# A change to a kernel

A Trainium2 kernel in raw Bass. Each change is traced through the code before it is run; then its result is given, and at the end why.

## The inputs

From the reference program:

~~~python
kernel_name = 'mk_adj_preln_d1_adj_r2_1d6a3f'
_drawn_inputs = setup_inputs
def setup_inputs(seed: int=0):
    np.random.seed(seed)
    _w = jnp.asarray
    def _rec_inputs():
        import jax
        import jax.numpy as jnp
        _gk = jax.random.key(seed)
        x = 0.0002141 + 1 * jax.random.normal(jax.random.fold_in(_gk, 1), (8192, 64), jnp.float32)
        _a = jax.random.bernoulli(jax.random.fold_in(_gk, 2), 0.000976562, (8192, 8192))
        _a = jnp.logical_or(_a, jnp.eye(8192, dtype=bool))
        _af = _a.astype(jnp.float32)
        _af = _af * jax.random.uniform(jax.random.fold_in(_gk, 3), (8192, 8192), jnp.float32, 0.05, 1)
        adj = _af
        return (x, adj)
    x, adj = _rec_inputs()
    def _L0_gnn_setup():
        import jax, jax.numpy as jnp
        import numpy as np
        N = 6144
        D_IN = 64
        D_OUT = 64
        BN_EPS = 1e-05
        LEAKY_SLOPE = 0.01
        def _normalize_adj(A):
            n = A.shape[0]
            idx = jnp.arange(n)
            A = A.at[idx, idx].add(1.0)
            d = jax.lax.rsqrt(A.sum(axis=1))
            return d[:, None] * A * d[None, :]
        key = jax.random.key(seed)
        k_h, k_w, k_b, k_a = jax.random.split(key, 4)
        H = jax.random.normal(k_h, (N, D_IN), dtype=jnp.float32)
        W = jax.random.normal(k_w, (D_IN, D_OUT), dtype=jnp.float32) * (1.0 / np.sqrt(D_IN))
        b = jax.random.normal(k_b, (D_OUT,), dtype=jnp.float32) * 0.01
        gamma = jnp.ones((D_OUT,), dtype=jnp.float32)
        beta = jnp.zeros((D_OUT,), dtype=jnp.float32)
        A = jax.random.uniform(k_a, (N, N), dtype=jnp.float32)
        return {'H': H, 'W': W, 'b': b, 'gamma': gamma, 'beta': beta, 'A': A}
    _L0_gnn_all = _L0_gnn_setup()
    _L0_gnn_in = {k: v for k, v in _L0_gnn_all.items() if k in ('W', 'b', 'gamma', 'beta')}
    del _L0_gnn_all
    return {'x': x, 'adj': adj, 'L0_gnn_W': _L0_gnn_in['W'], 'L0_gnn_b': _L0_gnn_in['b'], 'L0_gnn_gamma': _L0_gnn_in['gamma'], 'L0_gnn_beta': _L0_gnn_in['beta']}
def setup_inputs(seed=0):
    import zlib
    import numpy as np
    out = dict(_drawn_inputs(seed))
    spreads = {'L0_gnn_gamma': (1.0, 0.2), 'L0_gnn_beta': (0.0, 0.1)}
    factors = {'L0_gnn_b': 22.399}
    for name, (base, spread) in spreads.items():
        noise = np.random.default_rng([zlib.crc32(name.encode()), seed]).standard_normal(out[name].shape)
        drawn = base * np.exp(spread * noise) if base else spread * noise
        out[name] = jnp.asarray(drawn.astype(out[name].dtype))
    for name, factor in factors.items():
        out[name] = (out[name] * factor).astype(out[name].dtype)
    return out
~~~

## The kernel

This version passes the check below. Lines that stand in the diff are not repeated here, as marked.

~~~python
from contextlib import ExitStack
import concourse.bass as bass
from concourse import mybir
P = 128
N = 8192
F = 64
# ... lines 7 to 108 stand in the diff
    out_t = out.rearrange("(n p) f -> p n f", p=P)
    NB = N // P
    with ExitStack() as ctx:
        def sb(name, shape, dt=fp32):
            return ctx.enter_context(nc.sbuf_tensor(name, shape, dt))
        def sem(name):
# ... lines 115 to 121 stand in the diff
        lo = sb("lo", [P, RB, TS], fp32r)
        ysplit = sb("ysplit", [P, 2, RB, 2 * F], fp32r)
        closed = sb("closed", [P, TS])
        cst = sb("cst", [P, 2 * P + F])
        ident, half, fold = cst[:, 0:P], cst[:, P:2 * P], cst[:, 2 * P:2 * P + F]
        w2 = sb("w2", [P, 2 * F])
        bias = sb("bias", [P, F])
        gam, bet = sb("gam", [P, 1]), sb("bet", [P, 1])
        junk = sb("junk", [P, RB, TS], bf16)
        rowsum = sb("rowsum", [P, 2, RB, G])
        deg = sb("deg", [P, G, RB])
# ... lines 133 to 155 stand in the diff
        sums_v, sums_a = sem("sums_v"), sem("sums_a")
        diag_ready = sem("diag_ready")
        tp_ready, hi_ready, lo_ready = sem("tp_ready"), sem("hi_ready"), sem("lo_ready")
        used = sem("used")
        y_hi, y_lo = sem("y_hi"), sem("y_lo")
        chain_done = sem("chain_done")
        evacuated, folded, combined = sem("evacuated"), sem("folded"), sem("combined")
        scaled, z_tp, z_stat, z_copied = sem("scaled"), sem("z_tp"), sem("z_stat"), sem("z_copied")
        deg_ready, dinv_ready, y_ready = sem("deg_ready"), sem("dinv_ready"), sem("y_ready")
        v_step, p_step = sem("v_step"), sem("p_step")
        power_set = sem("power_set")
        xc_ready, sq_ready, var_ready, rstd_ready = sem("xc_ready"), sem("sq_ready"), sem("var_ready"), sem("rstd_ready")
        h_ready, ht_tp, ht_ready, x_mm, x_ready = sem("h_ready"), sem("ht_tp"), sem("ht_ready"), sem("x_mm"), sem("x_ready")
        xl_in = sem("xl_in")
        mv_ready, mean_mm, q_ready, var_mm, bnv_ready, bnr_ready, ab_ready = (
# ... lines 171 to 177 stand in the diff
        block = ctx.enter_context(nc.Block())
        @block.sync
        def _(sp):
# ... lines 181 to 197 stand in the diff
                sp.dma_start(out_t[:, CB * t:CB * (t + 1), :],
                             tail_o[:, CB * F * t:CB * F * (t + 1)]).then_inc(out_st, 16)
            sp.wait_ge(out_st, 16 * CH)
        @block.gpsimd
        def _(pool):
            nc.gpsimd.memset(power[:], -0.5).then_inc(power_set, 1)
            pool.wait_ge(power_set, 1)
            seen_groups = [0]
            def scale_group(g):
                pool.wait_ge(deg_ready, g + 1)
                nc.gpsimd.tensor_tensor(dinv[:, g], deg[:, g], power[:, 0:RB], ALU.pow).then_inc(dinv_ready, 1)
                pool.wait_ge(dinv_ready, g + 1)
                pool.wait_ge(x_ready, g // 2 + 1)
                rows = y[:, RB * g:RB * (g + 1), :]
                nc.gpsimd.tensor_tensor(rows, rows, dinv[:, g].unsqueeze(2).to_broadcast([P, RB, F]),
                                        ALU.mult).then_inc(y_ready, 1)
                pool.wait_ge(y_ready, g + 1)
            for n, step in enumerate(steps):
                u = step["use"]
                if u is not None:
                    m, c = u["m"], u["c"]
                    if c == u["g"]:
                        scale_group(c)
                    if m >= 2:
                        pool.wait_ge(used, RB * (m - 1))
                    rows = y[:, RB * c:RB * (c + 1), :]
                    s = ysplit[:, m % 2]
                    nc.gpsimd.tensor_copy(s[:, :, 0:F], rows).then_inc(y_hi, 1)
                    pool.wait_ge(y_hi, m + 1)
                    nc.gpsimd.tensor_tensor(s[:, :, F:2 * F], rows, s[:, :, 0:F].bitcast(fp32),
                                            ALU.subtract).then_inc(y_lo, 1)
                t = prologue(n, 1)
                if t is not None:
                    pool.wait_ge(var_ready, t + 1)
                    nc.gpsimd.tensor_tensor(rstd[:], var[:], power[:], ALU.pow).then_inc(rstd_ready, 1)
            pool.wait_ge(bnv_ready, 1)
            nc.gpsimd.tensor_tensor(fin[:, 3:4], fin[:, 2:3], power[:, 0:1], ALU.pow).then_inc(bnr_ready, 1)
        @block.tensor
        def _(pe):
# ... lines 237 to 243 stand in the diff
                if m >= 1:
# ... lines 245 to 265 stand in the diff
                        pe.wait_ge(combined, k)
                    else:
                        pe.wait_ge(ht_ready, CH)
                    for r in range(RB):
# ... lines 270 to 281 stand in the diff
                    last.then_inc(z_tp, 1)
            pe.wait_ge(const_in, 16)
            u_done = 0
            for n, step in enumerate(steps):
                t = prologue(n, 2)
                if t is not None:
                    pe.wait_ge(h_ready, t + 1)
                    for r in range(RB):
                        last = nc.tensor.transpose(m0[:, P * r:P * (r + 1)],
                                                   xc[:, 2 * r:2 * r + 2, :].rearrange("p b f -> p (b f)"), ident)
                    last.then_inc(ht_tp, 1)
                t = prologue(n, 3)
                if t is not None:
                    if t == 0:
                        pe.wait_ge(w_in, 32)
                    pe.wait_ge(ht_ready, t + 1)
                    if t >= 1:
                        pe.wait_ge(x_ready, t)
                    for r in range(RB):
                        last = nc.tensor.matmul(m1[:, P * r:P * (r + 1)], h_t[:, P * r:P * (r + 1)], w2[:],
                                                start=True, stop=True)
                    last.then_inc(x_mm, 1)
                u = step["use"]
                if u is None:
                    continue
                for j in range(RB):
                    transposes(u, j)
# ... lines 309 to 321 stand in the diff
            pe.wait_ge(q_ready, 1)
            nc.tensor.matmul(m0[:, 0:1], half, fin[:, 1:2], start=True, stop=True).then_inc(var_mm, 1)
            for t in range(CH):
                pe.wait_ge(act_done, t + 1)
                if t >= RB:
                    pe.wait_ge(out_ready, t - RB + 1)
                for r in range(RB):
                    at = CB * F * t + P * r
                    last = nc.tensor.transpose(tp[t % RB][:, P * r:P * (r + 1)], z[:, at:at + P], ident)
                last.then_inc(out_tp, 1)
        @block.scalar
        def _(act):
            act.dma_start(cst[:], consts).then_inc(const_in, 16)
            act.wait_ge(w_zero, 1)
            act.dma_start(w2[0:F, 0:F], w).then_inc(w_in, 16)
            act.dma_start(w2[F:P, F:P], w).then_inc(w_in, 16)
            act.dma_start(bias[:], b.unsqueeze(0).to_broadcast([P, F])).then_inc(small_in, 16)
# ... lines 339 to 358 stand in the diff
                    m = u["m"]
                    for j in range(RB):
                        act.wait_ge(tp_ready, RB * m + j + 1)
# ... lines 362 to 376 stand in the diff
                if t is not None:
                    act.wait_ge(xc_ready, t + 1)
                    nc.scalar.activation(sq, xc, ACT.Square).then_inc(sq_ready, 1)
                t = prologue(n, 2)
                if t is not None:
                    act.wait_ge(ht_tp, t + 1)
                    if t >= 1:
# ... lines 384 to 394 stand in the diff
                nc.scalar.activation(part, part, ACT.Identity, bias=fin[:, 6:7],
                                     scale=fin[:, 5:6]).then_inc(affine, 1)
        @block.vector
        def _(dve):
            nc.vector.memset(w2[:], 0.0).then_inc(w_zero, 1)
            own = [0]
            def link(ins):
# ... lines 402 to 430 stand in the diff
                u = step["use"]
                if u is not None:
                    m = u["m"]
                    for j in range(RB):
                        dve.wait_ge(hi_ready, RB * m + j + 1)
                        if m >= 1:
                            dve.wait_ge(used, RB * (m - 1) + j + 1)
# ... lines 438 to 446 stand in the diff
                    for r in range(RB):
                        at = diag[:, r, P * r:P * (r + 1)]
                        last = nc.vector.tensor_tensor(at, at, ident, ALU.add)
# ... lines 450 to 457 stand in the diff
                    xs = z[:, CB * F * t:CB * F * (t + 1)].rearrange("p (b f) -> p b f", f=F)
                    if t == 0:
                        dve.wait_ge(x_in, 16)
                        dve.wait_ge(const_in, 16)
                        dve.wait_ge(small_in, 80)
                    else:
                        dve.wait_ge(ht_tp, t)
                    link(nc.vector.tensor_reduce(mean[:].unsqueeze(2), xs, AX.X, ALU.add))
                    link(nc.vector.tensor_scalar(mean[:], mean[:], 1.0 / F, None, ALU.mult))
                    nc.vector.tensor_tensor(xc, xs, mean[:].unsqueeze(2).to_broadcast([P, CB, F]),
                                            ALU.subtract).then_inc(xc_ready, 1)
                t = prologue(n, 1)
                if t is not None:
                    dve.wait_ge(sq_ready, t + 1)
                    link(nc.vector.tensor_reduce(var[:].unsqueeze(2), sq, AX.X, ALU.add))
                    nc.vector.tensor_scalar(var[:], var[:], 1.0 / F, LN_EPS, ALU.mult, ALU.add).then_inc(var_ready, 1)
                t = prologue(n, 2)
                if t is not None:
                    dve.wait_ge(rstd_ready, t + 1)
                    link(nc.vector.tensor_scalar(xc, xc, 0.0, None, ALU.max))
                    nc.vector.tensor_tensor(xc, xc, rstd[:].unsqueeze(2).to_broadcast([P, CB, F]),
                                            ALU.mult).then_inc(h_ready, 1)
                t = prologue(n, 3)
                if t is not None:
                    dve.wait_ge(x_mm, t + 1)
                    nc.vector.tensor_tensor(y[:, CB * t:CB * (t + 1), :],
# ... lines 484 to 494 stand in the diff
            dve.wait_ge(mv_ready, 1)
            link(nc.vector.tensor_copy(fin[:, 4:5], m1[:, 0:1]))
            link(nc.vector.tensor_tensor(fin[:, 0:1], mv[:, 0:1], fin[:, 4:5], ALU.subtract))
            link(nc.vector.tensor_tensor(fin[:, 1:2], fin[:, 0:1], fin[:, 0:1], ALU.mult))
            nc.vector.tensor_tensor(fin[:, 1:2], fin[:, 1:2], mv[:, 1:2], ALU.add).then_inc(q_ready, 1)
            dve.wait_ge(var_mm, 1)
            nc.vector.tensor_scalar(fin[:, 2:3], m0[:, 0:1], BN_EPS, None, ALU.add).then_inc(bnv_ready, 1)
            dve.wait_ge(bnr_ready, 1)
            link(nc.vector.tensor_tensor(fin[:, 5:6], fin[:, 3:4], gam[:], ALU.mult))
            link(nc.vector.tensor_tensor(fin[:, 7:8], fin[:, 4:5], fin[:, 5:6], ALU.mult))
            nc.vector.tensor_tensor(fin[:, 6:7], bet[:], fin[:, 7:8], ALU.subtract).then_inc(ab_ready, 1)
            def leaky(t):
                dve.wait_ge(affine, t + 1)
                part = z[:, CB * F * t:CB * F * (t + 1)]
                nc.vector.scalar_tensor_tensor(part, part, SLOPE, part, ALU.mult, ALU.max).then_inc(act_done, 1)
            leaky(0)
            dve.wait_ge(xl_in, 16)
            for t in range(CH):
                if t + 1 < CH:
                    leaky(t + 1)
                dve.wait_ge(out_tp, t + 1)
                span = slice(CB * F * t, CB * F * (t + 1))
                nc.vector.tensor_tensor(tail_o[:, span], tp[t % RB][:], tail_x[:, span],
                                        ALU.add).then_inc(out_ready, 1)
def kernel(x, adj, L0_gnn_W, L0_gnn_b, L0_gnn_gamma, L0_gnn_beta):
    import numpy as np
    import concourse.bacc as bacc
    from concourse.bass_utils import run_bass_kernel_spmd
    eye = np.eye(P, dtype=np.float32)
    same = np.tile(np.eye(F, dtype=np.float32), (2, 1))
    consts = np.concatenate([eye, 0.5 * np.tile(same, (1, 2)), same], axis=1)
    arrays = {"x": x, "adj": adj, "w": L0_gnn_W, "b": L0_gnn_b, "gamma": L0_gnn_gamma, "beta": L0_gnn_beta,
              "consts": consts}
    arrays = {f"{k}_dram": np.ascontiguousarray(v) for k, v in arrays.items()}
    nc = bacc.Bacc("TRN2", target_bir_lowering=False, num_devices=1)
    args = [nc.dram_tensor(k, v.shape, mybir.dt.from_np(v.dtype), kind="ExternalInput").ap()
            for k, v in arrays.items()]
    out = nc.dram_tensor("out_dram", (N, F), mybir.dt.float32, kind="ExternalOutput").ap()
    layer_kernel(nc, *args, out)
    return run_bass_kernel_spmd(nc, [arrays], core_ids=[0]).results[0]["out_dram"]
~~~

## The check

Each version is built for the chip and then run in the instruction-level simulator with its race detector on. The run must end, and the outputs must be finite and agree with the reference within bounds. A version can fail by a data race, a semaphore race, a deadlock, NaN or inf, wrong values, a read of memory that it has not written, or a refusal by the build. The simulator fills memory that was never written with NaN and refuses most reads of bytes that still belong to an earlier tile. The race detector takes semaphore waits and drains, with what follows from them, as order. Queue order serves between TensorE's matmuls and transposes, except in the row-tile case below; on another engine it does not order a compute instruction's write after an earlier compute instruction's read, whatever the distance. It also counts as data races, when nothing orders them, two engines on one PSUM bank and 32-partition quadrant, reads included; two matmuls from different row tiles of one tiling mode into one bank and quadrant; and two Pool instructions in which different Q7 cores both read or both write the same 16 partitions, the cores being counted from each operand's start partition. A wait on an engine's compute instruction covers its earlier compute instructions. Most reads of SBUF or PSUM bytes last written under another tensor's name are refused, padding included.

## Change 1, to the kernel above

~~~diff
--- before.py
+++ after.py
@@ -7,102 +7,133 @@
 TS = 512
 G = N // TS
 RB = TS // P
-RING = 4
+RING = 5
 LAG = 3
-KEEP_FROM = (10, 13)
+BAND = 3
+N_KEEP = (BAND + 1) * BAND
+EARLY = {8: (0, 1), 9: (2, 3)}
+EARLY_TO = 8
+LAST_ROWS = (0, 12, 1, 13, 2, 14, 3, 4, 5, 6, 7, 8, 9, 10, 11)
 CH = 8
 CB = N // P // CH
 LN_EPS = 1e-5
 BN_EPS = 1e-5
 SLOPE = 0.01
 def make_schedule():
+    steps, uses, loads, chains = [], [], [], []
+    count = dict(ring=0, v=0, a=0)
+    arrived = {}
     kept = {}
+    busy = dict(v=0.0, a=0.0)
+    def load(g, c, again=False):
+        if c == g:
+            place = ("diag", 0)
+        elif not again and 0 < c - g <= BAND:
+            place = ("keep", (g % (BAND + 1)) * BAND + c - g - 1)
+        else:
+            place = ("ring", count["ring"] % RING)
+            count["ring"] += 1
+        arrived[place] = arrived.get(place, 0) + 1
+        loads.append(dict(g=g, c=c, place=place, nth=arrived[place], sum=None, use=None))
+        if place[0] != "ring":
+            kept[(g, c)] = loads[-1]
+        return loads[-1]
+    def new_chain(acc):
+        chains.append(dict(acc=acc, uses=[]))
+        return chains[-1]
+    def add_use(ld, chain):
+        u = dict(g=ld["g"], c=ld["c"], chain=chain, load=ld, m=len(uses))
+        uses.append(u)
+        chain["uses"].append(u)
+        ld["use"] = u
+        busy["v"] += 2.4
+        busy["a"] += 1.9
+        return u
+    def summed(ld):
+        now = 2.9 * len(loads)
+        for e in busy:
+            busy[e] = max(busy[e], now - 10)
+        by = "v" if ld["c"] == ld["g"] or busy["v"] + 2.2 <= busy["a"] + 2.45 else "a"
+        busy[by] += 2.2 if by == "v" else 2.45
+        count[by] += 1
+        ld["sum"] = (by, count[by])
+    row_chain = {}
     for g in range(G):
-        for c in range(g + 1, G):
-            if (g, c) >= KEEP_FROM:
-                kept[(g, c)] = len(kept)
-    steps, uses = [], []
-    def use(g, c, chain, src, load):
-        uses.append(dict(g=g, c=c, chain=chain, src=src, load=load, m=len(uses)))
-        return uses[-1]
-    loads = []
-    ring_at = [0]
-    arrived = {}
-    def load(g, c):
-        if c == g:
-            target = ("diag", 0)
-        elif (g, c) in kept:
-            target = ("keep", kept[(g, c)])
-        else:
-            target = ("ring", ring_at[0] % RING)
-            ring_at[0] += 1
-        arrived[target] = arrived.get(target, 0) + 1
-        loads.append(dict(g=g, c=c, target=target, nth=arrived[target]))
-        return loads[-1]
-    diag_load = {}
-    keep_load = {}
-    sums = {"v": 0, "a": 0}
-    for g in range(G):
-        pairs = min(g, G - 1 - g)
+        row_chain[g] = new_chain(g % 2)
+        lower, upper = list(range(g)), list(range(g + 1 + BAND, G)) + list(range(g + 1, min(g + 1 + BAND, G)))
         order = []
-        for i in range(pairs):
-            order += [(i, "a"), (g + 1 + i, "v")]
-        rest = range(2 * g + 1, G) if g < G / 2 else range(pairs, g)
-        order += [(c, "va"[n % 2]) for n, c in enumerate(rest)]
-        lowers = 0
-        for c, by in order:
+        while lower or upper:
+            if len(lower) * (G - 1 - g) >= len(upper) * g and lower:
+                order.append(lower.pop(0))
+            else:
+                order.append(upper.pop(0))
+        extra = []
+        if g >= 1:
+            extra.append((g - 1, g - 1, False, row_chain[g - 1]))
+        if g >= BAND + 1:
+            chain = new_chain((g - 1) % 2)
+            r = g - 1 - BAND
+            extra += [(r, c, False, chain) for c in range(r + 1, r + 1 + BAND)]
+        for r in EARLY.get(g, ()):
+            chain = new_chain((g - 1) % 2)
+            extra += [(r, c, True, chain) for c in range(r + 1 + BAND, EARLY_TO)]
+        first = min(2, g - 1)
+        gap = max(1, (G - 1 - first) // (len(extra) + 1))
+        lowers = since = 0
+        def do_extra():
+            r, c, again, chain = extra.pop(0)
+            ld = load(r, c, True) if again else kept[(r, c)]
+            steps.append(dict(kind="use", g=r, c=c, load=ld, use=add_use(ld, chain)))
+        for c in order:
+            started = lowers > first or (lowers == first and c < g)
+            if extra and started and (since % gap == 0 or c == g - 1 and extra[0][0:2] == (g - 1, g - 1)):
+                do_extra()
+            since += started
             ld = load(g, c)
-            sums[by] += 1
-            step = dict(kind="tile", g=g, c=c, load=ld, by=by, nth=sums[by], use=None)
-            ld["sum"] = (by, sums[by])
-            if (g, c) in kept:
-                keep_load[(g, c)] = ld
-            steps.append(step)
+            u = None
             if c < g:
-                if lowers == min(2, g - 1):
-                    dl = diag_load[g - 1]
-                    dl["use"] = use(g - 1, g - 1, g - 1, ("diag", 0), dl)
-                    steps.insert(-1, dict(kind="use", g=g - 1, c=g - 1, load=dl, use=dl["use"]))
-                step["use"] = use(g, c, g, ld["target"], ld)
-                ld["use"] = step["use"]
+                u = add_use(ld, row_chain[g])
                 lowers += 1
+            summed(ld)
+            steps.append(dict(kind="tile", g=g, c=c, load=ld, use=u))
+        while extra:
+            do_extra()
         ld = load(g, g)
-        diag_load[g] = ld
-        sums["v"] += 1
-        ld["sum"] = ("v", sums["v"])
-        steps.append(dict(kind="diag", g=g, c=g, load=ld, by="v", nth=sums["v"], use=None))
-    chain = G
-    for g in (0, 14, 1, 13, 2, 12, 3, 11, 4, 10, 5, 6, 7, 8, 9):
-        for n, c in enumerate(range(g + 1, G)):
-            ld = keep_load[(g, c)] if (g, c) in kept else load(g, c)
-            u = use(g, c, chain, ld["target"], ld)
-            ld["use"] = u
-            steps.append(dict(kind="use", g=g, c=c, load=ld, use=u))
-            if g == 0 and n == 1:
-                dl = diag_load[G - 1]
-                u = use(G - 1, G - 1, G - 1, ("diag", 0), dl)
-                dl["use"] = u
-                steps.append(dict(kind="use", g=G - 1, c=G - 1, load=dl, use=u))
-        chain += 1
-    chains = {}
-    for u in uses:
-        chains.setdefault(u["chain"], []).append(u)
-    closes = sorted(chains.values(), key=lambda us: us[-1]["m"])
-    for k, us in enumerate(closes):
-        for u in us:
-            u["first"] = u is us[0]
-            u["last"] = u is us[-1]
-            u["acc"] = u["chain"] % 2
-            u["ends"] = k
-    return steps, uses, loads, [us[-1] for us in closes], len(kept)
+        summed(ld)
+        steps.append(dict(kind="diag", g=g, c=g, load=ld, use=None, sums_a=count["a"]))
+    acc = 0
+    for n, g in enumerate(LAST_ROWS):
+        chain = new_chain(acc)
+        acc = 1 - acc
+        start = (EARLY_TO if g < EARLY_TO - BAND - 1 else g + 1 + BAND) if g < G - 1 - BAND else g + 1
+        for i, c in enumerate(range(start, G)):
+            if n == 0 and i == 2:
+                ld = kept[(G - 1, G - 1)]
+                steps.append(dict(kind="use", g=G - 1, c=G - 1, load=ld, use=add_use(ld, row_chain[G - 1])))
+            ld = kept[(g, c)] if c - g <= BAND else load(g, c, True)
+            steps.append(dict(kind="use", g=g, c=c, load=ld, use=add_use(ld, chain)))
+    chains.sort(key=lambda ch: ch["uses"][-1]["m"])
+    rows = [ch["uses"][0]["g"] for ch in chains]
+    finals = 0
+    for k, ch in enumerate(chains):
+        ch["k"], ch["g"] = k, rows[k]
+        ch["opens"] = rows[k] not in rows[:k]
+        ch["final"] = finals if rows[k] not in rows[k + 1:] else None
+        finals += ch["final"] is not None
+        begins = ch["uses"][0]["m"]
+        before = [o["k"] for o in chains[:k] if o["acc"] == ch["acc"]]
+        assert all(chains[o]["uses"][-1]["m"] < begins for o in before)
+        ch["after"] = max(before, default=None)
+    assert finals == G and len(uses) == G * G
+    return steps, uses, loads, chains
 def layer_kernel(nc, x, adj, w, b, gamma, beta, consts, out):
     fp32, fp32r, bf16 = mybir.dt.float32, mybir.dt.float32r, mybir.dt.bfloat16
     ACT, ALU, AX = mybir.ActivationFunctionType, mybir.AluOpType, mybir.AxisListType
-    steps, uses, loads, closing, n_keep = make_schedule()
+    steps, uses, loads, chains = make_schedule()
     close_at = {}
-    for k, u in enumerate(closing):
+    for ch in chains:
         for stage in range(1, 4):
-            close_at.setdefault(u["m"] + stage, []).append((stage, k))
+            close_at.setdefault(ch["uses"][-1]["m"] + stage, []).append((stage, ch))
     n_uses = len(uses)
     adj_t = adj.rearrange("(g r p) (c k) -> g c p r k", p=P, r=RB, k=TS)
     x_t = x.rearrange("(n p) f -> p n f", p=P)
@@ -115,7 +146,7 @@
             return ctx.enter_context(nc.semaphore(name))
         ring = sb("ring", [P, RING, RB, TS])
         diag = sb("diag", [P, RB, TS])
-        keep = sb("keep", [P, n_keep, RB, TS])
+        keep = sb("keep", [P, N_KEEP, RB, TS])
         y = sb("y", [P, NB, F])
         z = sb("z", [P, NB * F])
         hi = sb("hi", [P, RB, TS], fp32r)
@@ -133,23 +164,23 @@
         dinv = sb("dinv", [P, G, RB])
         power = sb("power", [P, CB])
         mean, var, rstd = sb("mean", [P, CB]), sb("var", [P, CB]), sb("rstd", [P, CB])
-        xc = keep[:, n_keep - 1, 0].rearrange("p (b f) -> p b f", f=F)
-        sq = keep[:, n_keep - 1, 1].rearrange("p (b f) -> p b f", f=F)
+        xc = keep[:, N_KEEP - 1, 0].rearrange("p (b f) -> p b f", f=F)
+        sq = keep[:, N_KEEP - 1, 1].rearrange("p (b f) -> p b f", f=F)
         stats = sb("stats", [P, G, 6])
         mv = sb("mv", [P, 2])
         fin = sb("fin", [P, 8])
         tail_x = keep[:, 0:2].rearrange("p a r k -> p (a r k)")
         tail_o = keep[:, 2:4].rearrange("p a r k -> p (a r k)")
-        h_t = keep[:, n_keep - 1, 2]
+        h_t = keep[:, N_KEEP - 1, 2]
         tp = [ctx.enter_context(nc.psum_tensor(f"tp{j}", [P, TS], fp32)) for j in range(RB)]
         acc = [ctx.enter_context(nc.psum_tensor(f"acc{j}", [P, TS], fp32)) for j in range(2)]
         m0 = ctx.enter_context(nc.psum_tensor("m0", [P, TS], fp32))
         m1 = ctx.enter_context(nc.psum_tensor("m1", [P, TS], fp32))
-        def tile(target):
-            kind, n = target
+        def tile(place):
+            kind, n = place
             return diag[:] if kind == "diag" else (ring if kind == "ring" else keep)[:, n]
         ring_in = [sem(f"ring_in{s}") for s in range(RING)]
-        keep_in = [sem(f"keep_in{s}") for s in range(n_keep)]
+        keep_in = [sem(f"keep_in{s}") for s in range(N_KEEP)]
         diag_in = sem("diag_in")
         x_in, small_in, const_in, w_in = sem("x_in"), sem("small_in"), sem("const_in"), sem("w_in")
         w_zero = sem("w_zero")
@@ -171,7 +202,7 @@
             sem(n) for n in ("mv_ready", "mean_mm", "q_ready", "var_mm", "bnv_ready", "bnr_ready", "ab_ready"))
         affine, act_done, out_tp, out_ready, out_st = sem("affine"), sem("act_done"), sem("out_tp"), sem("out_ready"), sem("out_st")
         def wait_load(eng, ld):
-            kind, n = ld["target"]
+            kind, n = ld["place"]
             eng.wait_ge(diag_in if kind == "diag" else (ring_in if kind == "ring" else keep_in)[n], 16 * ld["nth"])
         def prologue(n, stage):
             return n // 4 if n < 4 * CH and n % 4 == stage else None
@@ -181,17 +212,17 @@
             sp.dma_start(z[:], x_t).then_inc(x_in, 16)
             last = {}
             for ld in loads:
-                before = last.get(ld["target"])
+                before = last.get(ld["place"])
                 if before is not None:
-                    if "sum" in before and before["target"][0] != "diag":
+                    if before["sum"]:
                         sp.wait_ge(sums_v if before["sum"][0] == "v" else sums_a, before["sum"][1])
-                    if "use" in before:
+                    if before["use"]:
                         sp.wait_ge(tp_ready, RB * (before["use"]["m"] + 1))
-                kind, n = ld["target"]
+                kind, n = ld["place"]
                 s = diag_in if kind == "diag" else (ring_in if kind == "ring" else keep_in)[n]
-                sp.dma_start(tile(ld["target"]), adj_t[ld["g"], ld["c"]]).then_inc(s, 16)
-                last[ld["target"]] = ld
-            sp.wait_ge(tp_ready, RB * (1 + max(u["m"] for u in uses if u["src"][0] == "keep")))
+                sp.dma_start(tile(ld["place"]), adj_t[ld["g"], ld["c"]]).then_inc(s, 16)
+                last[ld["place"]] = ld
+            sp.wait_ge(tp_ready, RB * (1 + max(u["m"] for u in uses if u["load"]["place"][0] == "keep")))
             sp.dma_start(tail_x, x_t).then_inc(xl_in, 16)
             for t in range(CH):
                 sp.wait_ge(out_ready, t + 1)
@@ -237,7 +268,7 @@
             def transposes(u, j):
                 m = u["m"]
                 if j == 0:
-                    if u["src"][0] == "diag":
+                    if u["load"]["place"][0] == "diag":
                         pe.wait_ge(diag_ready, u["g"] + 1)
                     else:
                         wait_load(pe, u["load"])
@@ -245,21 +276,24 @@
                     pe.wait_ge(lo_ready, RB * (m - 1) + j + 1)
                 for r in range(RB):
                     last = nc.tensor.transpose(tp[j][:, P * r:P * (r + 1)],
-                                               tile(u["src"])[:, r, P * j:P * (j + 1)], ident)
+                                               tile(u["load"]["place"])[:, r, P * j:P * (j + 1)], ident)
                 last.then_inc(tp_ready, 1)
             def products(u, j):
-                m = u["m"]
+                m, ch = u["m"], u["chain"]
+                first, last = u is ch["uses"][0], u is ch["uses"][-1]
+                bank = acc[ch["acc"]][:]
                 if j == 0:
                     pe.wait_ge(y_lo, m + 1)
-                    if u["first"] and u["chain"] >= 2:
-                        pe.wait_ge(evacuated, [v["chain"] for v in closing].index(u["chain"] - 2) + 1)
+                    if first and ch["after"] is not None:
+                        pe.wait_ge(evacuated, ch["after"] + 1)
                 pe.wait_ge(hi_ready, RB * m + j + 1)
-                nc.tensor.matmul(acc[u["acc"]][:], ysplit[:, m % 2, j, :], hi[:, j, :],
-                                 start=u["first"] and j == 0, stop=False)
+                nc.tensor.matmul(bank, ysplit[:, m % 2, j, :], hi[:, j, :],
+                                 start=first and j == 0, stop=False)
                 pe.wait_ge(lo_ready, RB * m + j + 1)
-                nc.tensor.matmul(acc[u["acc"]][:], ysplit[:, m % 2, j, :], lo[:, j, :],
-                                 start=False, stop=u["last"] and j == RB - 1).then_inc(used, 1)
-            def close(stage, k):
+                nc.tensor.matmul(bank, ysplit[:, m % 2, j, :], lo[:, j, :],
+                                 start=False, stop=last and j == RB - 1).then_inc(used, 1)
+            def close(stage, ch):
+                k, g, f = ch["k"], ch["g"], ch["final"]
                 if stage == 2:
                     pe.wait_ge(evacuated, k + 1)
                     if k >= 1:
@@ -270,12 +304,10 @@
                         last = nc.tensor.matmul(m0[:, F * r:F * (r + 1)], closed[:, P * r:P * (r + 1)], fold,
                                                 start=True, stop=True)
                     last.then_inc(folded, 1)
-                if stage == 3 and k >= G - 1:
-                    f = k - (G - 1)
+                if stage == 3 and f is not None:
                     pe.wait_ge(scaled, f + 1)
                     if f >= 1:
                         pe.wait_ge(z_copied, f)
-                    g = closing[k]["g"]
                     for r in range(2):
                         last = nc.tensor.transpose(m1[:, P * r:P * (r + 1)],
                                                    z[:, 2 * P * g + P * r:2 * P * g + P * (r + 1)], ident)
@@ -309,13 +341,13 @@
                     v = RB * u["m"] + j - LAG
                     if v >= 0:
                         products(uses[v // RB], v % RB)
-                for stage, k in close_at.get(u["m"], ()):
-                    close(stage, k)
+                for stage, ch in close_at.get(u["m"], ()):
+                    close(stage, ch)
             for v in range(RB * n_uses - LAG, RB * n_uses):
                 products(uses[v // RB], v % RB)
             for m in range(n_uses, n_uses + 3):
-                for stage, k in close_at.get(m, ()):
-                    close(stage, k)
+                for stage, ch in close_at.get(m, ()):
+                    close(stage, ch)
             pe.wait_ge(mv_ready, 1)
             pe.wait_ge(z_copied, G)
             nc.tensor.matmul(m1[:, 0:1], half, mv[:, 0:1], start=True, stop=True).then_inc(mean_mm, 1)
@@ -339,20 +371,17 @@
             for s, v in ((gam, gamma), (bet, beta)):
                 for half_at in (0, F):
                     act.dma_start(s[half_at:half_at + F, :], v.unsqueeze(1)).then_inc(small_in, 16)
-            def close(stage, k):
+            def close(stage, ch):
+                k, g, f = ch["k"], ch["g"], ch["final"]
                 if stage == 1:
-                    act.wait_ge(chain_done_value(k)[0], chain_done_value(k)[1])
+                    act.wait_ge(used, RB * (ch["uses"][-1]["m"] + 1))
                     if k >= 1:
                         act.wait_ge(folded, k)
-                    nc.scalar.activation(closed[:], acc[closing[k]["acc"]][:], ACT.Copy).then_inc(evacuated, 1)
-                if stage == 3 and k >= G - 1:
-                    f = k - (G - 1)
-                    g = closing[k]["g"]
+                    nc.scalar.activation(closed[:], acc[ch["acc"]][:], ACT.Copy).then_inc(evacuated, 1)
+                if stage == 3 and f is not None:
                     act.wait_ge(z_stat, f + 1)
                     nc.scalar.activation(z[:, 2 * P * g:2 * P * (g + 1)], m1[:, 0:2 * P],
                                          ACT.Copy).then_inc(z_copied, 1)
-            def chain_done_value(k):
-                return used, RB * (closing[k]["m"] + 1)
             for n, step in enumerate(steps):
                 u = step["use"]
                 if u is not None:
@@ -362,15 +391,16 @@
                         if m >= 1:
                             act.wait_ge(used, RB * (m - 1) + j + 1)
                         nc.scalar.activation(hi[:, j, :], tp[j][:], ACT.Copy).then_inc(hi_ready, 1)
-                if step["kind"] == "tile" and step["by"] == "a":
+                if step["kind"] == "tile" and step["load"]["sum"][0] == "a":
                     wait_load(act, step["load"])
                     g, c = step["g"], step["c"]
                     if g >= 2:
                         act.wait_ge(deg_ready, g - 1)
-                    if step["nth"] > 1:
-                        act.wait_ge(sums_a, step["nth"] - 1)
+                    nth = step["load"]["sum"][1]
+                    if nth > 1:
+                        act.wait_ge(sums_a, nth - 1)
                     for r in range(RB):
-                        last = nc.scalar.activation(junk[:, r, :], tile(step["load"]["target"])[:, r, :], ACT.Copy,
+                        last = nc.scalar.activation(junk[:, r, :], tile(step["load"]["place"])[:, r, :], ACT.Copy,
                                                     accum_out=rowsum[:, g % 2, r, c:c + 1])
                     last.then_inc(sums_a, 1)
                 t = prologue(n, 0)
@@ -384,11 +414,11 @@
                         act.wait_ge(x_mm, t)
                     nc.scalar.activation(h_t, m0[:], ACT.Copy).then_inc(ht_ready, 1)
                 if u is not None:
-                    for stage, k in close_at.get(u["m"], ()):
-                        close(stage, k)
+                    for stage, ch in close_at.get(u["m"], ()):
+                        close(stage, ch)
             for m in range(n_uses, n_uses + 3):
-                for stage, k in close_at.get(m, ()):
-                    close(stage, k)
+                for stage, ch in close_at.get(m, ()):
+                    close(stage, ch)
             act.wait_ge(ab_ready, 1)
             for t in range(CH):
                 part = z[:, CB * F * t:CB * F * (t + 1)]
@@ -402,29 +432,24 @@
                 own[0] += 1
                 ins.then_inc(v_step, 1)
                 dve.wait_ge(v_step, own[0])
-            def close(stage, k):
-                g = closing[k]["g"]
+            def close(stage, ch):
+                k, g, f = ch["k"], ch["g"], ch["final"]
                 zg = z[:, 2 * P * g:2 * P * (g + 1)]
                 if stage == 2:
                     dve.wait_ge(folded, k + 1)
-                    if k < G - 1:
-                        nc.vector.tensor_copy(zg, m0[:, 0:2 * P]).then_inc(combined, 1)
+                    rows = zg.rearrange("p (r f) -> p r f", f=F)
+                    new = m0[:, 0:2 * P].rearrange("p (r f) -> p r f", f=F)
+                    if ch["opens"]:
+                        ins = nc.vector.tensor_copy(zg, m0[:, 0:2 * P])
                     else:
-                        f = k - (G - 1)
-                        rows = zg.rearrange("p (r f) -> p r f", f=F)
-                        new = m0[:, 0:2 * P].rearrange("p (r f) -> p r f", f=F)
-                        by = dinv[:, g].unsqueeze(2).to_broadcast([P, RB, F])
-                        if k > G - 1:
-                            nc.vector.tensor_tensor(rows, new, rows, ALU.add).then_inc(combined, 1)
-                            dve.wait_ge(combined, k + 1)
-                            nc.vector.tensor_tensor(rows, rows, by, ALU.mult).then_inc(scaled, 1)
-                        else:
-                            dve.wait_ge(dinv_ready, G)
-                            link(nc.vector.tensor_tensor(rows, new, by, ALU.mult))
-                            dve.sem_inc(combined, 1)
-                            dve.sem_inc(scaled, 1)
-                if stage == 3 and k >= G - 1:
-                    f = k - (G - 1)
+                        ins = nc.vector.tensor_tensor(rows, new, rows, ALU.add)
+                    ins.then_inc(combined, 1)
+                    if f is not None:
+                        dve.wait_ge(combined, k + 1)
+                        dve.wait_ge(dinv_ready, g + 1)
+                        nc.vector.tensor_tensor(rows, rows, dinv[:, g].unsqueeze(2).to_broadcast([P, RB, F]),
+                                                ALU.mult).then_inc(scaled, 1)
+                if stage == 3 and f is not None:
                     dve.wait_ge(z_tp, f + 1)
                     nc.vector.bn_stats(stats[:, f, :], m1[:, 0:2 * P]).then_inc(z_stat, 1)
             for n, step in enumerate(steps):
@@ -438,9 +463,9 @@
                         nc.vector.tensor_tensor(lo[:, j, :], tp[j][:], hi[:, j, :].bitcast(fp32),
                                                 ALU.subtract).then_inc(lo_ready, 1)
                 g, c = step["g"], step["c"]
-                if step["kind"] == "tile" and step["by"] == "v":
+                if step["kind"] == "tile" and step["load"]["sum"][0] == "v":
                     wait_load(dve, step["load"])
-                    nc.vector.tensor_reduce(rowsum[:, g % 2, :, c:c + 1], tile(step["load"]["target"]),
+                    nc.vector.tensor_reduce(rowsum[:, g % 2, :, c:c + 1], tile(step["load"]["place"]),
                                             AX.X, ALU.add).then_inc(sums_v, 1)
                 if step["kind"] == "diag":
                     wait_load(dve, step["load"])
@@ -450,8 +475,8 @@
                     last.then_inc(diag_ready, 1)
                     dve.wait_ge(diag_ready, g + 1)
                     nc.vector.tensor_reduce(rowsum[:, g % 2, :, c:c + 1], diag[:], AX.X, ALU.add).then_inc(sums_v, 1)
-                    dve.wait_ge(sums_v, step["nth"])
-                    dve.wait_ge(sums_a, max(s["nth"] for s in steps[:n] if s["kind"] == "tile" and s["by"] == "a"))
+                    dve.wait_ge(sums_v, step["load"]["sum"][1])
+                    dve.wait_ge(sums_a, step["sums_a"])
                     nc.vector.tensor_reduce(deg[:, g].unsqueeze(2), rowsum[:, g % 2], AX.X, ALU.add).then_inc(deg_ready, 1)
                 t = prologue(n, 0)
                 if t is not None:
@@ -484,11 +509,11 @@
                                             m1[:].rearrange("p (b f) -> p b f", f=F),
                                             bias[:].unsqueeze(1).to_broadcast([P, CB, F]), ALU.add).then_inc(x_ready, 1)
                 if u is not None:
-                    for stage, k in close_at.get(u["m"], ()):
-                        close(stage, k)
+                    for stage, ch in close_at.get(u["m"], ()):
+                        close(stage, ch)
             for m in range(n_uses, n_uses + 3):
-                for stage, k in close_at.get(m, ()):
-                    close(stage, k)
+                for stage, ch in close_at.get(m, ()):
+                    close(stage, ch)
             dve.wait_ge(z_stat, G)
             nc.vector.bn_aggr(mv[:], stats[:].rearrange("p g s -> p (g s)")).then_inc(mv_ready, 1)
             dve.wait_ge(mean_mm, 1)
~~~

### Trace

1. Hunks in order.
- Constants: `RING` 4→5, `BAND = 3`, `N_KEEP = 12`, early rows, `LAST_ROWS`.
- `make_schedule`: new order of loads, uses, sums and chains. Keep slots are now reused by `(g % (BAND + 1)) * BAND + c - g - 1`.
- `keep` has 12 slots, and `xc`, `sq`, `h_t` alias slot 11.
- SP: waits on the previous occupant's `sum` and `use`.
- PE: operand tile by `place`; `first`, `last` and `after` come from the chain; stage 3 is gated by `final`.
- ACT: stage 1 waits on `used`; sums use `nth`.
- DVE: stage 2 copies or adds into `z`, then scales when final; sums use `sums_a`.

2. Space. Old `KEEP_FROM = (10, 13)` keeps 3+4+3+2+1 = 13 tiles, plus ring 4 and diag 1, which is 18. The new count is 12+5+1 = 18 tiles of 4·512·4 = 8192 bytes per partition. Growth is nil, so this closes.

3. Does a load overwrite `xc`/`sq`/`h_t` while the prologue uses them? Slot 11 first belongs to (3,6), since 3%4=3 and c-g=3. The prologue covers steps 0 to 31. Row 0 takes steps 0–15, row 1 17 steps and row 2 17 steps, so row 3 starts at step 50 and (3,6) is near its end. SP issues in order, and the ring loads before it in row 3 wait for sums of occupants about five ring loads back, so after step 31. A DVE sum there follows `dve.wait_ge(x_mm, t + 1)` for t = 7, which covers PE's reads of `h_t` and `xc` and ACT's writes. This closes.

4. Is `y` scaled before use? Row g puts (g-1,g-1) first in `extra`, issued at lower c = min(2, g-1), before (g,g-1). Kept extras of row g use c = g-3..g-1, after it. Early extras have c ≤ 7 in rows 8 and 9. In the last part (15,15) goes in at i = 2 of row 0, whose columns start at 8, so c = 15 follows. The Pool `scale_group` order 0..15 holds.

5. Accumulator banks. Extras of row g use bank (g-1)%2, after chain g-1 ends in that bank, and the lowers of row g use the other. `pe.wait_ge(evacuated, ch["after"] + 1)` guards reuse.
Could a short chain lock PE? ACT's stage 1 of chain k waits `folded` k, which PE gives two uses after chain k-1 ends. In row 9 the uses run (5,8), (9,4), (2,6), (2,7), (9,5), (3,7), (9,6). Chain 2 ends two uses before chain 3's only use, and the next chain in that bank starts in row 10. In row 8, (4,7) is followed at once by (0,4), but the chain before it ended five uses earlier. No lock there.

6. Keep slot reuse. SP does, per load, `if before["use"]: sp.wait_ge(tp_ready, RB * (before["use"]["m"] + 1))`. The slot of (g, c) last held (g-4, c-4), whose use is an extra of row g itself (`r = g - 1 - BAND`). Is that use reachable before the load? It depends on the order in row g, so the rows are run by hand.
Row 4: L=4, U=11, gap = 13//5 = 2. Columns 8..15 come first in `upper`, then 5, 6, 7. Lower 2 goes with U=5 left, with extra (3,3) there. Counting `since`, (0,1) comes at 2, load (4,5) at 3, (0,2) at 4, load (4,6) at 5, (0,3) at 6 with load (4,7) after it. Each use precedes its load.
Row 10: `upper` is 14, 15, 11, 12, 13. Lower 2 starts the extras. (6,7) comes at 2 and load (10,11) at 4. Good.

7. Row 11: `upper` is 15, 12, 13, 14. Order: 44≥44 gives 0; 40<44 gives 15; 40≥33 gives 1; 36≥33 gives 2, with (10,10) before it; 32<33 gives 12 at `since` 1. Load (11,12) goes to slot 9, whose occupant (7,8) is used at `since` 2, after it in the list. Is that fatal? SP needs the transposes of (7,8). The use before it is (11,2), whose load is already issued, and (7,8) is resident. PE holds no sums, and the hi/lo work of (11,2) stands before the sum of (11,12) on ACT and DVE. PE therefore reaches the fourth `tp_ready` of (7,8), and SP goes on. This row survives.

8. Row 12: `upper` is `range(16, 16)`, empty, then 13, 14, 15. L=12, U=3, and the test is `len(lower) * 3 >= len(upper) * 12`. 36≥36 gives column 0. Then 33≥36 is false, so the second load of the row is (12,13).
`0 < c - g <= BAND` holds, so its place is ("keep", 0·3+0) = slot 0. The occupants of slot 0 are (0,1), (4,5), (8,9). `before` is (8,9), whose use is an extra of row 12 (r = 8).
Extras start only at `lowers == first` with first = 2, so before column 2 at the earliest. The first extra is (11,11), and (8,9) comes two started steps later.

9. Who can raise `tp_ready` to RB·(m(8,9)+1)? PE takes uses in m order: (12,0), (12,1), (11,11), (12,2), and others before (8,9). Use (12,1) begins with `wait_load(pe, u["load"])`. Its load comes after (12,13) in `loads`, and the only issuer is SP's loop `for ld in loads`, which stands at the wait for (8,9). PE waits for SP's DMA and SP waits for PE's transposes.
Can an older count meet PE's wait? `16 * ld["nth"]` asks for the arrival of exactly that load on its ring slot, so no. The cycle has no timing in it.
ACT or DVE also stops, at the sum of (12,13), which never arrives.

10. Remaining places. DVE stage 2 waits `combined` k+1 and then `dinv_ready` g+1; for final chains row g was scaled long before. `rows` is written only after `folded`, and chain 0 overwrites z[:, 0:256], read at step 0, with the `xc_ready` to `folded` waits between. The operands are legal: `m0` is the only PSUM input of the add. Waiting for the diag sum adds no cycle, because that sum precedes the next row.

11. Weighing. Space, banks, aliases and scaling show no fault. The slot-0 wait before (12,13) is a certain cycle on every schedule: SP needs the use of (8,9), which stands behind use (12,1), whose DMA SP has not issued. No earlier fault was found, so the forecast is a deadlock in row 12.

Verdict before the run: it deadlocks (chance of passing: 3 in 100).

### Result

The version deadlocked.

~~~text
DeadlockException: Deadlock detected!
simulate(): machine quiescent with 18 timeline(s) still parked — deadlock:
  core 0 I-14274: parked on SemWait { wait: SyncWait { sync_type: semaphore, id: 126, ant_name: Some("tp_ready"), wait_mode: sem_ge_imm, wait_value: Some(449), wait_reg: None }, receive_overhead_ns: 4 }
  core 0 I-1430: parked on SemWait { wait: SyncWait { sync_type: semaphore, id: 129, ant_name: Some("used"), wait_mode: sem_ge_imm, wait_value: Some(448), wait_reg: None }, receive_overhead_ns: 35 }
  core 0 I-18221: parked on SemWait { wait: SyncWait { sync_type: semaphore, id: 105, ant_name: Some("keep_in0"), wait_mode: sem_ge_imm, wait_value: Some(64), wait_reg: None }, receive_overhead_ns: 7 }
[cut]
~~~

## Trying a fix

Steps 8 and 9 found it. `keep_in0` 64 is the sum of (12,13), the slot's fourth arrival; `tp_ready` 449 is ACT's wait for use 112, (12,1); `used` 448 is Pool's for use 113. Placing each occupant's use before the reload also mends rows 13 and 14.

~~~diff
--- before.py
+++ after.py
@@ -90,4 +90,6 @@
                 do_extra()
             since += started
+            while (g - BAND - 1, c - BAND - 1) in [e[:2] for e in extra]:
+                do_extra()
             ld = load(g, c)
             u = None
~~~

Rows 12, 13 and 14 now run (g-1,g-1) and the first kept use right after column 0, so SP's wait names a use whose loads are issued. Row 11 moves (7,8) ahead of (11,12). The risk is a bank wait in the adjacent short chains: the preceding chain ends at least two uses before (g-1,g-1), so its fold comes in time. Space is unchanged. A hidden fault in the last part remains possible. Chance of passing: 87 in 100.

The patched version passed the check.

The pass confirms that the moved uses break the cycle; the patched version was not run on a chip. The patch cures the fault and keeps the change. It gives up the even spacing of some extras in rows 11 to 14, and in rows 12 to 14 takes (g-1,g-1) before column 1 instead of column 2. The order of columns could be mended instead. The feared bank wait did not lock the run.

## Why change 1 failed

The rule comes from the code: a FIFO of DMA issues must not wait for a use that needs a later DMA. Before the change each kept tile had a slot of its own, loaded once, so SP had no earlier occupant's use to wait for there. A chip would hang too: the cycle is in the program, and the Trainium skill's page "Debugging Trainium Hangs" names unsatisfiable waits.

The trace in hindsight. The forecast was right, by the right cause; steps 8 and 9 decided it. One clause is too wide: step 10 says that for final chains row g was scaled long before, but row 15's only chain is final and Pool makes its `dinv` at that chain's last use, (15,15). The `dinv_ready` wait covers it, so the conclusion stands. Recounted, the 13 old keep tiles, the start of row 3 at step 50 and the orders of rows 4, 10 and 11 hold. Step 7 rightly let row 11 survive, since the failing run got past it. Step 6 said that the rows were run by hand, yet steps 6 to 8 cover only rows 4, 10, 11 and 12; the failing run settles the others up to 11. By the same arithmetic (13,14) and (14,15) also preceded their occupants' uses. No run reached those rows unmended; the patched version puts the uses first there too, and it passed.

To carry over. When a schedule reloads a buffer slot whose old tile is still to be used, run the order for every row, the last ones included: the old tile's use must not stand behind a use whose load the same DMA queue issues later.
